# A change to a kernel

A Trainium2 kernel in Tile for eight cores. Each change is traced through the code before it is run; then its result is given, and at the end why.

## The inputs

From the reference program:

~~~python
kernel_name = 'mk_adj_preln_d2_adj_r2_e2e5a5'
~~~

The reference program's inputs, by name, type and shape, before any split over the cores:

~~~text
x: bfloat16 [32, 256, 128]
adj: bfloat16 [256, 256]
L0_gnn_W1: bfloat16 [128, 128]
L0_gnn_b1: bfloat16 [128]
L0_gnn_W2: bfloat16 [128, 128]
L0_gnn_b2: bfloat16 [128]
L1_gnn_Wg0: bfloat16 [128, 128]
L1_gnn_bg0: bfloat16 [128]
L1_gnn_Wg1: bfloat16 [128, 128]
L1_gnn_bg1: bfloat16 [128]
L1_gnn_Wih: bfloat16 [4, 512, 128]
L1_gnn_Whh: bfloat16 [4, 512, 128]
L1_gnn_bih: bfloat16 [4, 512]
L1_gnn_bhh: bfloat16 [4, 512]
~~~

## The kernel

This version passes the check below. Parts that the changes do not touch are left out, as marked.

~~~python
import concourse.bass as bass
import concourse.tile as tile
from concourse import mybir
F32 = mybir.dt.float32
F16 = mybir.dt.float16
BF = mybir.dt.bfloat16
U32 = mybir.dt.uint32
ALU = mybir.AluOpType
AF = mybir.ActivationFunctionType
AX = mybir.AxisListType
PSUM = bass.MemoryType.PSUM
N = 256
# ... lines 13 to 19 left out
def consts(c):
    nc, p = c.nc, c.cp
    c.ident = p.tile([128, 128], F32, name="ident")
    nc.vector.memset(c.ident[:], 1.0)
    nc.gpsimd.affine_select(out=c.ident[:], in_=c.ident[:], pattern=[[-1, 128]], base=0, channel_multiplier=1,
                            compare_op=ALU.is_equal, fill=0.0)
    c.identb = p.tile([128, 128], BF, name="identb")
    nc.vector.tensor_copy(c.identb[:], c.ident[:])
    c.identh = p.tile([128, 128], F16, name="identh")
    nc.vector.tensor_copy(c.identh[:], c.ident[:])
    c.newg = None
    c.e64 = p.tile([128, 1], F32, name="e64")
    nc.vector.tensor_scalar_mul(c.e64[:], c.ident[:, 0:1], 64.0)
    c.ones = p.tile([128, 128], F32, name="ones")
    nc.vector.memset(c.ones[:], 1.0)
# ... lines 35 to 48 left out
def laplacian(c, adj):
    nc, p, w, pp = c.nc, c.cp, c.wp, c.pp
    ab = p.tile([128, 2, 256], BF, name="adjb")
# ... lines 52 to 55 left out
    tp = pp.tile([128, 2, 256], F32, name="tp", tag="b2")
# ... lines 57 to 65 left out
    dg = w.tile([128, 2], F32, name="dg")
# ... lines 67 to 97 left out
    t1 = w.tile([128, 1], F32, name="t1")
    nc.vector.tensor_reduce(t1[:], junk[:, :, 0:128], axis=AX.XY, op=ALU.add)
    ps = pp.tile([128, 1], F32, name="psm", tag="sm")
# ... lines 101 to 107 left out
    t2 = w.tile([128, 1], F32, name="t2")
    nc.vector.tensor_reduce(t2[:], junk[:], axis=AX.XY, op=ALU.add)
    ps2 = pp.tile([128, 1], F32, name="psm2", tag="sm")
    bcast_sum(c, ps2[:], [t2[:]])
    t3 = w.tile([128, 1], F32, name="t3")
    nc.vector.tensor_scalar(t3[:], ps2[:], 1.0 / N, 1e-20, op0=ALU.mult, op1=ALU.add)
    s0 = w.tile([128, 1], F32, name="s0")
# ... lines 115 to 121 stand in the diff
    Ql = p.tile([128, 2, 256], F16, name="Ql")
    QTh = p.tile([128, 2, 256], F16, name="QTh")
    for t in (Q64, Qh, Ql, QTh):
        POOL.memset(t[:], 0.0)
    identh = c.identh
    K = [p.tile([32, 32], F32, name="Kp%d" % i) for i in range(2)]
    for t in K:
        POOL.memset(t[:], 0.0)
        POOL.affine_select(out=t[:], in_=t[:], pattern=[[-1, 32]], base=16, channel_multiplier=1,
                           compare_op=ALU.not_equal, fill=1.0)
        POOL.affine_select(out=t[:], in_=t[:], pattern=[[-1, 32]], base=-16, channel_multiplier=1,
                           compare_op=ALU.not_equal, fill=1.0)
# ... lines 134 to 150 left out
        X = w.tile([128, 2, 32], F32, name="X", bufs=2)
        s2 = w.tile([128, 1], F32, name="s2", bufs=3)
# ... lines 153 to 159 left out
        POOL.tensor_tensor(out=s2[:], in0=c.s[:], in1=rho[:], op=ALU.mult)
# ... lines 161 to 167 left out
        mm = pp.tile([16, 16], F32, name="mm", tag="b2")
# ... lines 169 to 185 left out
        up = pp.tile([128, 2, 256], F32, name="up", tag="b2")
# ... lines 187 to 214 left out
    S1 = w.tile([128, 2, 2], F32, name="S", bufs=5)
    V.memset(S1[:], 0.0)
    V.tensor_copy(S1[:, 1, 0:1], c.e64[:])
    H = w.tile([128, 2, 3], F16, name="H", bufs=3)
    L = w.tile([128, 2, 3], F16, name="L", bufs=3)
# ... lines 220 to 222 left out
    zz = pp.tile([128, 2, 2], F32, name="zz", tag="z")
# ... lines 224 to 228 left out
    V.tensor_tensor(out=L[:, :, 1], in0=S1[:, 0, :], in1=H[:, :, 1], op=ALU.subtract)
# ... lines 230 to 238 left out
        POOL.tensor_tensor(out=Ql[:, :, k], in0=Q64[:, :, k], in1=Qh[:, :, k], op=ALU.subtract)
    def bc(t, b, j):
        return t[:, b, j:j + 1].to_broadcast([128, 128])
    with c.tc.manual_schedule():
        for k in range(getattr(c, "kmax", N)):
# ... lines 244 to 257 left out
            dots = pp.tile([128, 2], F32, name="dots", tag="dots")
# ... lines 259 to 288 left out
                S2 = w.tile([128, 2, 2], F32, name="S", bufs=5)
                Hn = w.tile([128, 2, 3], F16, name="H", bufs=3)
# ... lines 291 to 360 left out
            H = w.tile([128, 2, 3], F16, name="H", bufs=3)
            L = w.tile([128, 2, 3], F16, name="L", bufs=3)
# ... lines 363 to 367 left out
            zz = pp.tile([128, 2, 2], F32, name="zz", tag="z")
# ... lines 369 to 373 left out
            V.tensor_tensor(out=L[:, :, 1], in0=SP[:, 1, 0, :], in1=H[:, :, 1], op=ALU.subtract)
# ... lines 375 to 378 left out
            if k + GLAG in switch:
                bgs.append(project(proj0, k, c.rho_next))
                proj0 = k
# ... lines 382 to 388 stand in the diff
        for b in range(2):
            nc.tensor.matmul(aq[:, m, :], A[:, b, m * 128:(m + 1) * 128], Q[:, b, :], start=b == 0, stop=b == 1)
# ... lines 391 to 395 left out
    ds = pp.tile([128, 2, 256], F32, name="ds", tag="b2")
# ... lines 397 to 405 left out
    zero = p.tile([128, 256], F32, name="zero")
# ... lines 407 to 413 left out
    for o in range(2):
        nc.vector.tensor_tensor_scan(out=g[:, 2 + o:256:2], data0=rho[:, o:254:2], data1=zero[:, 0:127],
                                     initial=e[:, 0:1], op0=ALU.mult, op1=ALU.add)
    ig = p.tile([128, 256], F32, name="ig")
# ... lines 418 to 425 stand in the diff
    nc.vector.tensor_copy(rr[:, 0:1], e[:, 0:1])
    nc.vector.tensor_tensor(out=rr[:, 1:256], in0=e[:, 1:256], in1=e[:, 0:255], op=ALU.add)
    t = w.tile([128, 256], F32, name="gt", bufs=1)
    lo = p.tile([128, 1], F32, name="lo")
    wd = p.tile([128, 1], F32, name="wd")
    hi = w.tile([128, 1], F32, name="hi")
    nc.vector.tensor_tensor(out=t[:], in0=d, in1=rr[:], op=ALU.subtract)
    nc.vector.tensor_reduce(lo[:], t[:], axis=AX.X, op=ALU.min)
    nc.vector.tensor_tensor(out=t[:], in0=d, in1=rr[:], op=ALU.add)
# ... lines 435 to 594 stand in the diff
    c.F2 = F2
    LT = p.tile([128, 2, 256], F32, name="LT")
    LTh = p.tile([128, 2, 256], F16, name="LTh")
    LTl = p.tile([128, 2, 256], F16, name="LTl")
    POOL.memset(LT[:], 0.0)
    POOL.memset(LTl[:], 0.0)
    for b in range(2):
        POOL.tensor_copy(LT[:, b, b * 128:(b + 1) * 128], c.ident[:])
    POOL.tensor_copy(LTh[:], LT[:])
    np_ = LUN // 8
    st = {}
    prog = [dict(P=[], A=[], D1=[], D2=[]) for _ in range(10 * np_ + 12)]
    def at(s, site, f, *a):
# ... lines 608 to 613 left out
        POOL.tensor_tensor(out=t[:], in0=st["Z", q][:, 8 + h, :].unsqueeze(1).to_broadcast([128, 8, 8]),
                           in1=c.ident[:, o:o + 8].unsqueeze(2).to_broadcast([128, 8, 8]), op=ALU.mult)
# ... lines 616 to 640 left out
        V.scalar_tensor_tensor(out=t[:, 0:1], in0=F2[:, k:k + 1], scalar=-1.0, in1=m, op0=ALU.add, op1=ALU.add)
        V.reciprocal(t[:, 1:2], t[:, 0:1])
        st["rp"] = t
    def fin(q, j):
        Z = st["Z", q]
# ... lines 646 to 648 left out
        POOL.tensor_tensor(out=l[:, 0:n], in0=Z[:, j + 1:10, j], in1=st["rp"][:, 1:2].to_broadcast([128, n]), op=ALU.mult)
        POOL.tensor_tensor(out=o[:, 0:n, :], in0=l[:, 0:n].unsqueeze(2).to_broadcast([128, n, 8]),
                           in1=Z[:, j:j + 1, :].to_broadcast([128, n, 8]), op=ALU.mult)
        POOL.tensor_tensor(out=Z[:, j + 1:10, :], in0=Z[:, j + 1:10, :], in1=o[:, 0:n, :], op=ALU.subtract)
# ... lines 653 to 657 left out
        V.tensor_tensor(out=t[:], in0=st["Z", q][:, 8:10, :].unsqueeze(2).to_broadcast([128, 2, 8, 8]),
                        in1=st["bc"][:].unsqueeze(1).to_broadcast([128, 2, 8, 8]), op=ALU.mult)
# ... lines 660 to 664 left out
        V.tensor_tensor(out=st["Z", q][:, 8:10, :], in0=st["Y"][:], in1=st["r"][:], op=ALU.subtract)
    def x3(q):
        t = w.tile([128, 2, 24], F16, name="x3", bufs=2)
        X = st["Z", q][:, 8:10, :]
        POOL.tensor_copy(t[:, :, 0:8], X)
        POOL.tensor_tensor(out=t[:, :, 16:24], in0=X, in1=t[:, :, 0:8], op=ALU.subtract)
# ... lines 671 to 689 left out
        lo = 8 * (q + 1)
# ... lines 691 to 695 left out
        lo = 8 * (q + 1)
        V.tensor_tensor(out=LT[:, b, lo:LUN], in0=LT[:, b, lo:LUN], in1=st["d"][:, b, lo:LUN], op=ALU.subtract)
    def lthi(q, b):
        lo = 8 * (q + 1)
        ACT.copy(LTh[:, b, lo:LUN], LT[:, b, lo:LUN])
    def ltlo(q, b):
        lo = 8 * (q + 1)
        V.tensor_tensor(out=LTl[:, b, lo:LUN], in0=LT[:, b, lo:LUN], in1=LTh[:, b, lo:LUN], op=ALU.subtract)
# ... lines 704 to 720 left out
        POOL.tensor_tensor(out=t[:], in0=st["Y"][:, h, :].unsqueeze(2).to_broadcast([128, 8, 8]),
                           in1=c.ident[:, o:o + 8].unsqueeze(1).to_broadcast([128, 8, 8]), op=ALU.mult)
# ... lines 723 to 767 left out
def lu_rest(c):
    while c.lupos < len(c.lu):
# ... lines 770 to 776 stand in the diff
    nc, p, w, pp = c.nc, c.cp, c.wp, c.pp
    v = w.tile([128, 256], F32, name="vv", bufs=1)
    nc.vector.tensor_tensor(out=v[:, 0:255], in0=c.z[:, 0:255], in1=c.z[:, 1:256], op=ALU.add)
    nc.vector.tensor_tensor(out=v[:, 0:255], in0=v[:, 0:255], in1=c.sig[:, 0:255], op=ALU.mult)
    x = w.tile([128, 4], F32, name="xl", bufs=1)
    for i, (o, st) in enumerate(((127, 256), (63, 128), (31, 64), (15, 32))):
# ... lines 783 to 792 left out
    for i in (2, 1, 0):
        t = w.tile([128, 1], F32, name="tsg", bufs=4)
        nc.vector.tensor_tensor(out=t[:], in0=x[:, i:i + 1], in1=s[:], op=ALU.subtract)
        s2 = w.tile([128, 1], F32, name="ssg", bufs=4)
# ... lines 797 to 820 left out
def load_weights(c, ins):
    nc, p, w, pp = c.nc, c.cp, c.wp, c.pp
    W = {}
    for i, k in enumerate(("L0_gnn_W1", "L0_gnn_W2", "L1_gnn_Wg0", "L1_gnn_Wg1")):
        t = p.tile([128, 128], BF, name="w_" + k)
        nc.sync.dma_start(out=t[:], in_=ins[k][:, :])
        W[k] = t
    rows = p.tile([1, 4, 128], BF, name="brows")
    for i, k in enumerate(("L0_gnn_b1", "L0_gnn_b2", "L1_gnn_bg0", "L1_gnn_bg1")):
        nc.sync.dma_start(out=rows[:, i, :], in_=ins[k][:].rearrange("(o d) -> o d", o=1))
    c.brows = rows
    b1 = w.tile([128, 1], BF, name="b1b")
    nc.sync.dma_start(out=b1[:], in_=ins["L0_gnn_b1"][:].rearrange("(d o) -> d o", o=1))
    c.b1 = p.tile([128, 1], F32, name="b1f")
    nc.vector.tensor_copy(c.b1[:], b1[:])
    onesb = p.tile([1, 128], BF, name="onesb")
    nc.vector.memset(onesb[:], 1.0)
    c.onesb = onesb
    c.wl = {}
    for nm in ("L1_gnn_Wih", "L1_gnn_Whh"):
        raw = p.tile([128, 4, 4, 128], BF, name="raw" + nm)
        nc.sync.dma_start(out=raw[:], in_=ins[nm][:, :, :].rearrange("s (g r) h -> r s g h", g=4))
        wt = p.tile([128, 4, 4, 128], BF, name="wt" + nm)
        for s in range(4):
            tp = pp.tile([128, 4, 128], BF, name="wtp", tag="sm")
            for g in range(4):
                nc.tensor.transpose(tp[:, g, :], raw[:, s, g, :], c.identb[:])
            nc.scalar.copy(wt[:, s, :, :], tp[:])
        c.wl[nm] = wt
    bb = w.tile([128, 2, 16], BF, name="bb", bufs=1)
    for i, nm in enumerate(("L1_gnn_bih", "L1_gnn_bhh")):
        nc.sync.dma_start(out=bb[:, i, :], in_=ins[nm][:, :].rearrange("s (g r) -> r (s g)", g=4))
    c.bl = p.tile([128, 16], F32, name="bl")
    nc.vector.tensor_tensor(out=c.bl[:], in0=bb[:, 0, :], in1=bb[:, 1, :], op=ALU.add)
    rs = pp.tile([1, 256], F32, name="rsum", tag="sm")
    oc = p.tile([128, 1], BF, name="onecol")
    nc.vector.memset(oc[:], 1.0)
    for b in range(2):
        nc.tensor.matmul(rs[:], oc[:], c.adjT[:, b, :], start=b == 0, stop=b == 1)
    c.rsum = p.tile([1, 2, 256], BF, name="rsumb")
    nc.vector.tensor_copy(c.rsum[:, 0, :], rs[:])
    nc.vector.tensor_tensor(out=c.rsum[:, 1, :], in0=rs[:], in1=c.rsum[:, 0, :], op=ALU.subtract)
    c.W = W
def layernorm_relu(c, xt, h, tag):
    nc, w = c.nc, c.wp
    st = w.tile([128, 8], F32, name=tag + "sum", bufs=1)
    nc.vector.tensor_reduce(st[:], xt[:], axis=AX.X, op=ALU.add)
    mu = w.tile([128, 8], F32, name=tag + "mu", bufs=1)
    nc.vector.tensor_scalar_mul(mu[:], st[:], -1.0 / 128)
    xc = w.tile([128, 8, 128], F32, name="lnxc", bufs=1)
    for i in range(8):
        nc.vector.tensor_scalar(xc[:, i, :], xt[:, i, :], mu[:, i:i + 1], None, op0=ALU.add)
    sq = w.tile([128, 8, 128], F32, name="lnsq", bufs=1)
    nc.vector.tensor_tensor(out=sq[:], in0=xc[:], in1=xc[:], op=ALU.mult)
    vs = w.tile([128, 8], F32, name=tag + "vs", bufs=1)
    nc.vector.tensor_reduce(vs[:], sq[:], axis=AX.X, op=ALU.add)
    nc.vector.tensor_scalar(vs[:], vs[:], 1.0 / 128, 1e-5, op0=ALU.mult, op1=ALU.add)
    rs = w.tile([128, 8], F32, name=tag + "rs", bufs=1)
    rsqrt(c, w, rs[:], vs[:], 8, tag + "rq")
    for i in range(8):
        nc.vector.tensor_scalar(h[:, i, :], xc[:, i, :], rs[:, i:i + 1], 0.0, op0=ALU.mult, op1=ALU.max)
def gather_u(c):
    nc, p, tc = c.nc, c.cp, c.tc
    every = p.tile([128, 8, 64], BF, name="uall")
    mine = c.uc[:].rearrange("p b i -> p (b i)")
    with tc.collective(replica_groups=[list(range(8))], shared_outs=[every[:]], sems=1) as cc:
        (recv,) = cc.sems
        cc.remote_dma_broadcast_einops(every[:], mine, remote_sem=recv, repeat="R p f -> S p R f")
        cc.wait_inc(recv, 16, acquire=[every[:]])
    c.U = p.tile([128, 2, 256], BF, name="U")
    for b in range(2):
        nc.vector.tensor_copy(c.U[:, b, :].rearrange("p (r i) -> p r i", r=8), every[:].rearrange("p r (b i) -> p b r i", b=2)[:, b, :, :])
    tp = c.pp.tile([128, 2, 256], BF, name="utp", tag="b2")
    for i in range(2):
        for j in range(2):
            nc.tensor.transpose(tp[:, j, i * 128:(i + 1) * 128], c.U[:, i, j * 128:(j + 1) * 128], c.identb[:])
    c.UT = p.tile([128, 2, 256], BF, name="UT")
    nc.scalar.copy(c.UT[:], tp[:])
def load_x(c, ins):
    nc, p, w = c.nc, c.cp, c.wp
    xb = p.tile([128, 8, 128], BF, name="xb")
    nc.sync.dma_start(out=xb[:].rearrange("p (b n) d -> p b n d", b=4), in_=ins["x"][:, :, :].rearrange("b (n p) d -> p b n d", p=128))
    c.x0 = p.tile([128, 8, 128], F32, name="x0")
    nc.vector.tensor_copy(c.x0[:], xb[:])
    c.h0 = p.tile([128, 8, 128], BF, name="h0")
    layernorm_relu(c, c.x0, c.h0, "ln0")
def spectral_gnn(c):
    nc, p, w, pp = c.nc, c.cp, c.wp, c.pp
    h1 = w.tile([128, 4, 256], BF, name="h1", bufs=1)
    agg = w.tile([128, 4, 256], BF, name="agg", bufs=1)
    for b in range(4):
        ps = pp.tile([128, 256], F32, name="agp", tag="g%d" % (b % 2))
# ... lines 913 to 915 left out
    for q in range(2):
        ps = pp.tile([128, 512], F32, name="h1p", tag="g%d" % q)
        nc.tensor.matmul(ps[:], c.W["L0_gnn_W1"][:], agg[:, 2 * q:2 * q + 2, :], start=True, stop=True)
        nc.scalar.activation(h1[:, 2 * q:2 * q + 2, :].rearrange("p a m -> p (a m)"), ps[:], AF.Relu, bias=c.b1[:])
    o2 = w.tile([128, 8, 128], BF, name="o2", bufs=1)
    for b in range(4):
        ps = pp.tile([128, 2, 128], F32, name="o2p", tag="g%d" % (b % 2))
        for mb in range(2):
            nc.tensor.matmul(ps[:, mb, :], h1[:, b, mb * 128:(mb + 1) * 128], c.W["L0_gnn_W2"][:], start=True, stop=False)
            nc.tensor.matmul(ps[:, mb, :], c.onesb[:], c.brows[:, 1, :], start=False, stop=True)
        nc.vector.tensor_copy(o2[:, 2 * b:2 * b + 2, :], ps[:])
    c.x1 = p.tile([128, 8, 128], F32, name="x1")
    o2v = o2[:].rearrange("p (b m) d -> p b m d", b=4)
    x1v = c.x1[:].rearrange("p (b n) d -> p b n d", b=4)
    x0v = c.x0[:].rearrange("p (b n) d -> p b n d", b=4)
    for n in range(2):
        ps = pp.tile([128, 4, 128], F32, name="xop", tag="g%d" % n)
        for m in range(2):
            nc.tensor.matmul(ps[:], c.UT[:, m, n * 128:(n + 1) * 128], o2v[:, :, m, :], start=m == 0, stop=m == 1)
        nc.vector.tensor_tensor(out=x1v[:, :, n, :], in0=x0v[:, :, n, :], in1=ps[:], op=ALU.add)
    c.h2 = p.tile([128, 8, 128], BF, name="h2")
    layernorm_relu(c, c.x1, c.h2, "ln1")
def gcn_lstm(c):
    nc, p, w, pp = c.nc, c.cp, c.wp, c.pp
    h = c.h2
    for layer in range(2):
        ag = w.tile([128, 4, 256], BF, name="ag%d" % layer, bufs=1)
        for b in range(4):
            ps = pp.tile([128, 256], F32, name="agq", tag="g%d" % (b % 2))
            for s in range(2):
                nc.tensor.matmul(ps[:], h[:, 2 * b + s, :], c.adjT[:, s, :], start=s == 0, stop=s == 1)
            nc.vector.tensor_copy(ag[:, b, :], ps[:])
        if layer == 0:
            hn = w.tile([128, 8, 128], BF, name="hn", bufs=1)
            for b in range(4):
                ps = pp.tile([128, 2, 128], F32, name="hnp", tag="g%d" % (b % 2))
                for t in range(2):
                    nc.tensor.matmul(ps[:, t, :], ag[:, b, t * 128:(t + 1) * 128], c.W["L1_gnn_Wg0"][:], start=True, stop=False)
                    for q in range(2):
                        nc.tensor.matmul(ps[:, t, :], c.rsum[:, q, t * 128:(t + 1) * 128], c.brows[:, 2, :], start=False, stop=q == 1)
                nc.vector.tensor_scalar_max(hn[:, 2 * b:2 * b + 2, :], ps[:], 0.0)
            h = hn
        else:
            hT = p.tile([128, 4, 256], BF, name="hT")
            for b in range(4):
                ps = pp.tile([128, 256], F32, name="hTp", tag="g%d" % (b % 2))
                nc.tensor.matmul(ps[:], c.W["L1_gnn_Wg1"][:], ag[:, b, :], start=True, stop=False)
                for q in range(2):
                    nc.tensor.matmul(ps[:], c.brows[:, 3, :], c.rsum[:, q, :], start=False, stop=q == 1)
                nc.vector.tensor_scalar_max(hT[:, b, :], ps[:], 0.0)
    for s in range(1, 5):
# ... lines 967 to 969 left out
        for ck in range(4 // nb):
# ... lines 971 to 973 left out
            for t in range(s):
                xin = hT[:, bs, t:t + (nw - 1) * s + 1:s]
                gt = {}
                for g in ((0, 2, 3) if t == 0 else (0, 1, 2, 3)):
                    ps = pp.tile([128, nb, nw], F32, name="gp%d" % g, tag="l%d" % g)
# ... lines 979 to 992 left out
                if t == s - 1:
                    nc.vector.tensor_tensor(out=hT[:, bs, s - 1:s * nw:s], in0=gt[3][:], in1=tc_[:], op=ALU.mult)
                else:
                    hp = w.tile([128, nb, nw], BF, name="hp", bufs=2)
                    nc.vector.tensor_tensor(out=hp[:], in0=gt[3][:], in1=tc_[:], op=ALU.mult)
                cp_ = cn
    c.xo = p.tile([128, 8, 128], BF, name="xo")
    for b in range(4):
        tp = pp.tile([128, 2, 128], BF, name="otp", tag="g%d" % (b % 2))
        for t in range(2):
            nc.tensor.transpose(tp[:, t, :], hT[:, b, t * 128:(t + 1) * 128], c.identb[:])
# ... lines 1004 to 1010 stand in the diff
        cc.wait_inc(recv, 16, acquire=[every[:]])
    ov = out[:, :, :].rearrange("(r b) (n p) d -> r p b n d", r=8, p=128)
    engs = [nc.sync, nc.scalar]
    for r in range(8):
        engs[r % 2].dma_start(out=ov[r], in_=every[:, r, :].rearrange("p (b n d) -> p b n d", b=4, n=2))
# ... lines 1016 to 1037 stand in the diff
~~~

## The check

Each version is built for the chip and then run in the instruction-level simulator with its race detector on. The run must end, and the outputs must be finite and agree with the reference within bounds. A version can fail by a data race, a semaphore race, a deadlock, NaN or inf, wrong values, a read of memory that it has not written, or a refusal by the build. The simulator fills memory that was never written with NaN and refuses most reads of bytes that still belong to an earlier tile. Tile gives a tile its slot at its first write; tiles of one tag take their slots in the order in which the code first writes them, while other ready work may be reordered; a deadlock over slots is found when the kernel is built.

## Change 1, to the kernel above

~~~diff
--- before.py
+++ after.py
@@ -115,7 +115,7 @@
     rsqrt(c, w, s0[:], t3[:], 1, "rs0")
     c.A0, c.s0 = A, s0
 def lanczos(c, lu=None):
-    nc, p, w, pp = c.nc, c.cp, c.wp, c.pp
+    nc, p, w, pp = c.nc, c.ep, c.wp, c.pp
     V, ACT, PE, POOL = nc.vector, nc.scalar, nc.tensor, nc.gpsimd
     Q64 = p.tile([128, 2, 256], F32, name="Q64")
     Qh = p.tile([128, 2, 256], F16, name="Qh")
@@ -382,7 +382,7 @@
         while bgs:
             bg()
 def tridiag(c):
-    nc, p, w, pp = c.nc, c.cp, c.wp, c.pp
+    nc, p, w, pp = c.nc, c.ep, c.wp, c.pp
     Q, A = c.Q64, c.A0
     aq = pp.tile([128, 2, 256], F32, name="aq", tag="b2")
     for m in range(2):
@@ -418,8 +418,15 @@
     nc.vector.reciprocal(ig[:], g[:])
     dg = p.tile([128, 256], F32, name="dg_")
     nc.vector.tensor_tensor(out=dg[:], in0=d, in1=ig[:], op=ALU.mult)
-    nig = p.tile([128, 256], F32, name="nig")
-    nc.vector.tensor_scalar_mul(nig[:], ig[:], -1.0)
+    c.ig4 = p.tile([128, 4, 2, 32], F32, name="ig4")
+    c.dg4 = p.tile([128, 4, 2, 32], F32, name="dg4")
+    c.ig16 = p.tile([128, 2, 16, 16], F32, name="ig16")
+    c.dg16 = p.tile([128, 2, 16, 16], F32, name="dg16")
+    for v, t4, t16 in ((ig, c.ig4, c.ig16), (dg, c.dg4, c.dg16)):
+        for o in range(2):
+            u = v[:, ::-1] if o else v[:]
+            nc.scalar.copy(t4[:, :, o, :], u[:, 0:128].rearrange("p (i s) -> p s i", s=4))
+            nc.gpsimd.tensor_copy(t16[:, o, :, :], u.rearrange("p (i s) -> p s i", s=16))
     isg = p.tile([128, 256], F32, name="isg")
     rsqrt(c, w, isg[:], g[:], 256, "rsg")
     rr = w.tile([128, 256], F32, name="rr", bufs=1)
@@ -435,160 +442,280 @@
     nc.vector.tensor_reduce(hi[:], t[:], axis=AX.X, op=ALU.max)
     nc.vector.tensor_scalar_add(lo[:], lo[:], -1e-5)
     nc.vector.scalar_tensor_tensor(out=wd[:], in0=hi[:], scalar=1e-5, in1=lo[:], op0=ALU.add, op1=ALU.subtract)
-    c.d, c.e, c.g, c.ig, c.dg, c.nig, c.isg, c.lo, c.wd, c.zero = d, e, g, ig, dg, nig, isg, lo, wd, zero
+    c.d, c.e, c.g, c.ig, c.dg, c.isg, c.lo, c.wd, c.zero = d, e, g, ig, dg, isg, lo, wd, zero
+F1, F2N = 8, 12
+NG = 8 * 128 * F1
 def lanes(c, pid):
-    nc, p, w = c.nc, c.cp, c.wp
-    ji = p.tile([128, 8], F32, name="ji")
-    sub = p.tile([128, 1], F32, name="sub")
-    pi = w.tile([128, 1], mybir.dt.int32, name="pi")
+    nc, p, w = c.nc, c.ep, c.wp
+    I32 = mybir.dt.int32
+    pi = w.tile([128, 1], I32, name="pi")
     nc.gpsimd.iota(pi[:], pattern=[[0, 1]], base=0, channel_multiplier=1)
-    pj = w.tile([128, 1], mybir.dt.int32, name="pj")
-    nc.vector.tensor_scalar(pj[:], pi[:], 3, None, op0=ALU.bitwise_and)
-    nc.vector.tensor_copy(sub[:], pj[:])
-    nc.vector.tensor_scalar(pj[:], pi[:], 2, None, op0=ALU.logical_shift_right)
-    j0 = w.tile([128, 1], F32, name="j0")
-    nc.vector.tensor_copy(j0[:], pj[:])
+    pj = w.tile([128, 3], I32, name="pj")
+    nc.vector.tensor_scalar(pj[:, 0:1], pi[:], 3, None, op0=ALU.bitwise_and)
+    nc.vector.tensor_scalar(pj[:, 1:2], pi[:], 2, None, op0=ALU.logical_shift_right)
+    nc.vector.tensor_copy(pj[:, 2:3], pi[:])
+    fj = w.tile([128, 3], F32, name="fj")
+    nc.vector.tensor_copy(fj[:], pj[:])
+    tab = w.tile([128, 3, 8], F32, name="tab")
     for r in range(8):
-        nc.vector.tensor_scalar(ji[:, r:r + 1], j0[:], -2.0, 256.0 - 64.0 * r, op0=ALU.mult, op1=ALU.add)
-    c.thr = p.tile([128, 1], F32, name="thr")
+        nc.vector.tensor_scalar(tab[:, 0, r:r + 1], fj[:, 1:2], -2.0, 256.0 - 64.0 * r, op0=ALU.mult, op1=ALU.add)
+        nc.vector.tensor_scalar(tab[:, 1, r:r + 1], fj[:, 2:3], float(F1), 1.0 + 128.0 * F1 * r, op0=ALU.mult, op1=ALU.add)
+        nc.vector.memset(tab[:, 2, r:r + 1], 32.0 * r)
+    c.me = p.tile([128, 3], F32, name="me")
     if pid is None:
-        nc.vector.tensor_copy(c.thr[:], ji[:, 0:1])
+        nc.vector.tensor_copy(c.me[:], tab[:, :, 0])
     else:
-        nc.vector.tensor_copy(c.thr[:], ji[:, bass.ds(pid, 1)])
-    c.sub = sub
+        nc.vector.tensor_copy(c.me[:].unsqueeze(2), tab[:, :, bass.ds(pid, 1)])
+    c.thr = c.me[:, 0:1]
     bo = p.tile([128, 128], F32, name="bo")
     nc.vector.memset(bo[:], 1.0)
-    nc.gpsimd.affine_select(out=bo[:].rearrange("p (q s) -> p q s", s=4), in_=bo[:].rearrange("p (q s) -> p q s", s=4),
-                            pattern=[[-4, 32], [0, 4]], base=0, channel_multiplier=1, compare_op=ALU.is_ge, fill=0.0)
-    nc.gpsimd.affine_select(out=bo[:].rearrange("p (q s) -> p q s", s=4), in_=bo[:].rearrange("p (q s) -> p q s", s=4),
-                            pattern=[[4, 32], [0, 4]], base=3, channel_multiplier=-1, compare_op=ALU.is_ge, fill=0.0)
+    bov = bo[:].rearrange("p (q s) -> p q s", s=4)
+    nc.gpsimd.affine_select(out=bov, in_=bov, pattern=[[-4, 32], [0, 4]], base=0, channel_multiplier=1, compare_op=ALU.is_ge, fill=0.0)
+    nc.gpsimd.affine_select(out=bov, in_=bov, pattern=[[4, 32], [0, 4]], base=3, channel_multiplier=-1, compare_op=ALU.is_ge, fill=0.0)
     c.bo = bo
-    F = 48
-    fr = w.tile([128, F], mybir.dt.int32, name="fr")
-    nc.gpsimd.iota(fr[:], pattern=[[1, F]], base=1, channel_multiplier=0)
-    ff = p.tile([128, F], F32, name="ff")
+    fr = w.tile([128, 16], I32, name="fr")
+    nc.gpsimd.iota(fr[:], pattern=[[1, 16]], base=0, channel_multiplier=0)
+    ff = w.tile([128, 16], F32, name="ff")
     nc.vector.tensor_copy(ff[:], fr[:])
+    c.ff1 = p.tile([128, F1], F32, name="ff1")
+    nc.vector.tensor_scalar(c.ff1[:], ff[:, 0:F1], c.me[:, 1:2], 1.0 / (NG + 1), op0=ALU.add, op1=ALU.mult)
     s48 = w.tile([128, 1], F32, name="s48")
-    nc.vector.tensor_scalar_mul(s48[:], sub[:], float(F))
-    nc.vector.tensor_scalar(ff[:], ff[:], s48[:], 1.0 / (4 * F + 1), op0=ALU.add, op1=ALU.mult)
-    c.ff = ff
-def sturm(c, npass=3):
-    nc, p, w, pp = c.nc, c.cp, c.wp, c.pp
-    F, CH = 48, 8
-    for ps_ in range(npass):
-        lam = w.tile([128, F], F32, name="lam")
-        nc.vector.tensor_scalar(lam[:], c.ff[:], c.wd[:], c.lo[:], op0=ALU.mult, op1=ALU.add)
-        up = [None, None]
-        G = 2
-        FG = F // G
-        nmm = 0
-        for ch in range(128 // CH):
-            at = w.tile([128, CH, 2, F], F32, name="at", bufs=2)
-            for i in range(CH):
-                k = ch * CH + i
-                nc.gpsimd.tensor_scalar(at[:, i, 0, :], lam[:], c.nig[:, k:k + 1], c.dg[:, k:k + 1], op0=ALU.mult, op1=ALU.add)
-                nc.gpsimd.tensor_scalar(at[:, i, 1, :], lam[:], c.nig[:, 255 - k:256 - k], c.dg[:, 255 - k:256 - k], op0=ALU.mult, op1=ALU.add)
-            us = []
-            for gi in range(G):
-                us.append(w.tile([128, CH, 2, FG], F32, name="us%d" % gi, bufs=2))
-            for i in range(CH):
-                k = ch * CH + i
-                for gi in range(G):
-                    fs = slice(gi * FG, (gi + 1) * FG)
-                    if k == 0:
-                        nc.vector.tensor_copy(us[gi][:, 0, :, :], at[:, 0, :, fs])
-                    else:
-                        r = w.tile([128, 2, FG], F32, name="r%d" % gi, bufs=2)
-                        nc.vector.reciprocal(r[:], up[gi])
-                        nc.vector.tensor_tensor(out=us[gi][:, i, :, :], in0=at[:, i, :, fs], in1=r[:], op=ALU.subtract)
-                    up[gi] = us[gi][:, i, :, :]
-            if ch == 128 // CH - 1:
-                for gi in range(G):
-                    r = w.tile([128, 2, FG], F32, name="r%d" % gi, bufs=2)
-                    nc.vector.reciprocal(r[:, 0, :], us[gi][:, CH - 1, 0, :])
-                    nc.vector.tensor_tensor(out=us[gi][:, CH - 1, 1, :], in0=us[gi][:, CH - 1, 1, :], in1=r[:, 0, :], op=ALU.subtract)
-            for gi in range(G):
-                sg = w.tile([128, CH, 2, FG], BF, name="sg%d" % gi, bufs=2)
-                nc.scalar.activation(sg[:], us[gi][:], AF.Sign)
-                nch = 128 // CH
-                for i in range(CH):
-                    for q in range(2):
-                        first = ch == 0 and i == 0 and q == 0
-                        lastm = ch == nch - 1 and i == CH - 1 and q == 1
-                        a = pp.tile([128, FG], F32, name="acc%d" % gi, tag=("dots", "z")[gi]) if first else c.acc[gi]
-                        if first:
-                            c.acc = getattr(c, "acc", [None, None])
-                            c.acc[gi] = a
-                        nc.tensor.matmul(a[:], c.identb[:], sg[:, i, q, :], start=first, stop=lastm)
-        ind = w.tile([128, F], F32, name="ind")
-        for gi in range(G):
-            nc.vector.tensor_scalar(ind[:, gi * FG:(gi + 1) * FG], c.acc[gi][:], c.thr[:], None, op0=ALU.is_ge)
-        cnt = w.tile([128, 1], F32, name="cnt")
-        nc.vector.tensor_reduce(cnt[:], ind[:], axis=AX.X, op=ALU.add)
-        tot = pp.tile([128, 1], F32, name="tot", tag="sm")
-        nc.tensor.matmul(tot[:], c.bo[:], cnt[:], start=True, stop=True)
-        wn = p.tile([128, 1], F32, name="wn%d" % ps_)
-        nc.vector.tensor_scalar_mul(wn[:], c.wd[:], 1.0 / (4 * F + 1))
-        ln = p.tile([128, 1], F32, name="ln%d" % ps_)
-        nc.vector.scalar_tensor_tensor(out=ln[:], in0=tot[:], scalar=wn[:], in1=c.lo[:], op0=ALU.mult, op1=ALU.add)
-        c.lo, c.wd = ln, wn
+    nc.vector.tensor_scalar(s48[:], fj[:, 0:1], float(F2N), 1.0, op0=ALU.mult, op1=ALU.add)
+    c.ff2 = p.tile([128, F2N], F32, name="ff2")
+    nc.vector.tensor_scalar(c.ff2[:], ff[:, 0:F2N], s48[:], 1.0 / (4 * F2N + 1), op0=ALU.add, op1=ALU.mult)
+    se = w.tile([128, 2, 32, 4], I32, name="se", bufs=1)
+    nc.gpsimd.iota(se[:], pattern=[[128, 2], [-1, 32], [0, 4]], base=0, channel_multiplier=1)
+    sf = w.tile([128, 256], F32, name="sf", bufs=1)
+    nc.vector.tensor_copy(sf[:], se[:].rearrange("p b q s -> p (b q s)"))
+    c.sel = p.tile([128, 2, 128], F32, name="sel")
+    nc.vector.tensor_scalar(c.sel[:].rearrange("p b l -> p (b l)"), sf[:], c.me[:, 2:3], None, op0=ALU.is_equal)
+    tr = w.tile([128, 256], I32, name="tr", bufs=1)
+    nc.gpsimd.iota(tr[:], pattern=[[-2, 256]], base=256, channel_multiplier=0)
+    c.trow = p.tile([128, 256], F32, name="trow")
+    nc.vector.tensor_copy(c.trow[:], tr[:])
+    c.onesb128 = p.tile([128, 1], BF, name="onesb128")
+    nc.vector.memset(c.onesb128[:], 1.0)
+def inertia(c, x, F, tag):
+    S = c.wp.tile([128, F], F32, name="S" + tag, bufs=1)
+    with c.tc.tile_pool(name="in" + tag, bufs=1) as w:
+        inertia_(c, w, x, F, tag, S)
+    return S
+def inertia_(c, w, x, F, tag, S):
+    nc, pp = c.nc, c.pp
+    V, ACT, PE, POOL = nc.vector, nc.scalar, nc.tensor, nc.gpsimd
+    SF = 2 * F
+    nx = w.tile([128, F], F32, name="nx" + tag, bufs=1)
+    V.tensor_scalar_mul(nx[:], x[:], -1.0)
+    C = w.tile([128, 2, 4, 2, 32, F], F32, name="C" + tag, bufs=1)
+    al = w.tile([128, 4, 2, 32, F], F32, name="al" + tag, bufs=1)
+    POOL.memset(C[:, 1, 0], 1.0)
+    for f in range(F):
+        V.scalar_tensor_tensor(out=al[:].rearrange("p s d i f -> p (s d i) f")[:, :, f], in0=c.ig4[:].rearrange("p s d i -> p (s d i)"), scalar=nx[:, f:f + 1],
+                               in1=c.dg4[:].rearrange("p s d i -> p (s d i)"), op0=ALU.mult, op1=ALU.add)
+    POOL.tensor_copy(C[:, 1, 1], al[:, 1])
+    POOL.tensor_tensor(out=C[:, 1, 2], in0=al[:, 2], in1=al[:, 1], op=ALU.mult)
+    ACT.copy(C[:, 0, 0], al[:, 0])
+    POOL.tensor_scalar(C[:, 1, 2], C[:, 1, 2], -1.0, None, op0=ALU.add)
+    V.tensor_tensor(out=C[:, 0, 1], in0=al[:, 1], in1=al[:, 0], op=ALU.mult)
+    V.tensor_scalar(C[:, 0, 1], C[:, 0, 1], -1.0, None, op0=ALU.add)
+    V.tensor_tensor(out=C[:, 0, 2], in0=al[:, 2], in1=C[:, 0, 1], op=ALU.mult)
+    V.tensor_tensor(out=C[:, 0, 2], in0=C[:, 0, 2], in1=al[:, 0], op=ALU.subtract)
+    V.tensor_tensor(out=C[:, 0, 3], in0=al[:, 3], in1=C[:, 0, 2], op=ALU.mult)
+    V.tensor_tensor(out=C[:, 0, 3], in0=C[:, 0, 3], in1=C[:, 0, 1], op=ALU.subtract)
+    V.tensor_tensor(out=C[:, 1, 3], in0=al[:, 3], in1=C[:, 1, 2], op=ALU.mult)
+    V.tensor_tensor(out=C[:, 1, 3], in0=C[:, 1, 3], in1=al[:, 1], op=ALU.subtract)
+    H = w.tile([128, 33, 4, 2, F], F32, name="PH" + tag, bufs=1)
+    V.memset(H[:, 0, 0:3], 0.0)
+    V.memset(H[:, 0, 3], 1.0)
+    sg = w.tile([128, 33, 4, 2, F], BF, name="sg" + tag, bufs=1)
+    pr = w.tile([128, 128 * SF], BF, name="pr" + tag, bufs=1)
+    NA = 16 * SF
+    acc = pp.tile([128, NA], F32, name="acc" + tag, tag="dots")
+    st = H[:, 0, 2:4]
+    rc = None
+    sgf = sg[:].rearrange("p i s d f -> p (i s d f)")
+    done = 3
+    CB = 8
+    nmm = [0]
+    tot_mm = 128 * SF // (CB * 4 * SF) * (CB * 4 * SF // NA)
+    def signs(i1):
+        nonlocal done
+        hi = 4 * (i1 + 1)
+        lo = done
+        first = 3 if lo == 3 else lo
+        ACT.activation(sgf[:, first * SF:hi * SF], H[:].rearrange("p i s d f -> p (i s d f)")[:, first * SF:hi * SF], AF.Sign)
+        a = (3 if lo == 3 else lo - 1)
+        n = (hi - 1 - a)
+        POOL.tensor_tensor(out=pr[:, (a - 3) * SF:(a - 3 + n) * SF], in0=sgf[:, a * SF:(a + n) * SF], in1=sgf[:, (a + 1) * SF:(a + 1 + n) * SF], op=ALU.mult)
+        o = (a - 3) * SF
+        while o < (a - 3 + n) * SF:
+            nmm[0] += 1
+            PE.matmul(acc[:], c.identb[:], pr[:, o:o + NA], start=o == 0, stop=o + NA == 128 * SF)
+            o += NA
+        done = hi
+    def inv_mag(nm, st):
+        a = w.tile([128, 2, 2, F], F32, name=nm + "a" + tag, bufs=2)
+        V.scalar_tensor_tensor(out=a[:].rearrange("p k d f -> p (k d f)"), in0=st.rearrange("p k d f -> p (k d f)"), scalar=-1.0,
+                               in1=st.rearrange("p k d f -> p (k d f)"), op0=ALU.mult, op1=ALU.max)
+        m = w.tile([128, 2, F], F32, name=nm + "m" + tag, bufs=2)
+        V.tensor_tensor(out=m[:], in0=a[:, 0], in1=a[:, 1], op=ALU.add)
+        r = w.tile([128, 2, F], F32, name=nm + "r" + tag, bufs=2)
+        V.reciprocal(r[:], m[:])
+        return r
+    for i in range(32):
+        t1 = w.tile([128, 4, 2, F], F32, name="t1" + tag, bufs=2)
+        t2 = w.tile([128, 4, 2, F], F32, name="t2" + tag, bufs=2)
+        V.tensor_tensor(out=t1[:], in0=C[:, 0, :, :, i, :], in1=st[:, 1:2].to_broadcast([128, 4, 2, F]), op=ALU.mult)
+        V.tensor_tensor(out=t2[:], in0=C[:, 1, :, :, i, :], in1=st[:, 0:1].to_broadcast([128, 4, 2, F]), op=ALU.mult)
+        V.tensor_tensor(out=H[:, i + 1], in0=t1[:], in1=t2[:], op=ALU.subtract)
+        st = H[:, i + 1, 2:4]
+        if i % 4 == 1:
+            rc = inv_mag("mx", st)
+        elif i % 4 == 2:
+            s2 = w.tile([128, 2, 2, F], F32, name="s2x" + tag, bufs=2)
+            V.tensor_tensor(out=s2[:], in0=st, in1=rc[:].unsqueeze(1).to_broadcast([128, 2, 2, F]), op=ALU.mult)
+            st = s2[:]
+        if i % CB == CB - 1:
+            signs(i + 1)
+    rc = inv_mag("mm", st)
+    qp = w.tile([128, 2, 2, F], F32, name="qp" + tag, bufs=1)
+    V.tensor_tensor(out=qp[:], in0=st, in1=rc[:].unsqueeze(1).to_broadcast([128, 2, 2, F]), op=ALU.mult)
+    ps = w.tile([128, 2, F], F32, name="ps" + tag, bufs=1)
+    V.tensor_tensor(out=ps[:], in0=qp[:, :, 0, :], in1=qp[:, :, 1, :], op=ALU.mult)
+    g = w.tile([128, 4, F], F32, name="gx" + tag, bufs=1)
+    V.tensor_tensor(out=g[:, 0], in0=ps[:, 1], in1=ps[:, 0], op=ALU.subtract)
+    ACT.activation(g[:, 1], g[:, 0], AF.Sign)
+    V.tensor_tensor(out=g[:, 2], in0=g[:, 1], in1=sg[:, 32, 3, 1, :], op=ALU.mult)
+    V.tensor_tensor(out=g[:, 2], in0=g[:, 2], in1=sg[:, 32, 3, 0, :], op=ALU.subtract)
+    V.tensor_tensor(out=g[:, 3], in0=g[:, 2], in1=sg[:, 32, 2, 0, :], op=ALU.mult)
+    V.tensor_reduce(S[:], acc[:].rearrange("p (k f) -> p f k", f=F), axis=AX.X, op=ALU.add)
+    V.tensor_tensor(out=S[:], in0=S[:], in1=g[:, 3], op=ALU.add)
+def sturm(c):
+    nc, p, w, pp, tc = c.nc, c.ep, c.wp, c.pp, c.tc
+    V, PE = nc.vector, nc.tensor
+    x = w.tile([128, F1], F32, name="x1s", bufs=1)
+    V.tensor_scalar(x[:], c.ff1[:], c.wd[:], c.lo[:], op0=ALU.mult, op1=ALU.add)
+    S = inertia(c, x, F1, "a")
+    tj = pp.tile([128, 2], F32, name="tj", tag="sm")
+    ind = w.tile([128, F1, 256], BF, name="ind", bufs=1)
+    for f in range(F1):
+        (nc.gpsimd if f % 3 == 2 else V).tensor_scalar(ind[:, f, :], c.trow[:], S[:, f:f + 1], None, op0=ALU.is_le)
+    for b in range(2):
+        for f in range(F1):
+            PE.matmul(tj[:, b:b + 1], ind[:, f, b * 128:(b + 1) * 128], c.onesb128[:], start=f == 0, stop=f == F1 - 1)
+    mine = p.tile([128, 2], F32, name="tmine")
+    V.tensor_copy(mine[:], tj[:])
+    every = p.tile([128, 8, 2], F32, name="tall")
+    if c.solo:
+        V.memset(every[:], 0.0)
+        V.tensor_copy(every[:, 0, :], mine[:])
+    else:
+        with tc.collective(replica_groups=[list(range(8))], shared_outs=[every[:]], sems=1) as cc:
+            (recv,) = cc.sems
+            cc.remote_dma_broadcast_einops(every[:], mine[:], remote_sem=recv, repeat="R p f -> S p R f")
+            cc.wait_inc(recv, 16, acquire=[every[:]])
+    ts = w.tile([128, 2], F32, name="ts", bufs=1)
+    V.tensor_reduce(ts[:], every[:].rearrange("p r b -> p b r"), axis=AX.X, op=ALU.add)
+    if c.solo:
+        V.tensor_copy(ts[:], c.solo_t[:])
+    tl = pp.tile([128, 1], F32, name="tl", tag="sm")
+    for b in range(2):
+        PE.matmul(tl[:], c.sel[:, b, :], ts[:, b:b + 1], start=b == 0, stop=b == 1)
+    wn = w.tile([128, 2], F32, name="wn", bufs=1)
+    V.tensor_scalar_mul(wn[:, 0:1], c.wd[:], 1.0 / (NG + 1))
+    lo = w.tile([128, 2], F32, name="lo2", bufs=1)
+    V.scalar_tensor_tensor(out=lo[:, 0:1], in0=tl[:], scalar=wn[:, 0:1], in1=c.lo[:], op0=ALU.mult, op1=ALU.add)
+    x2 = w.tile([128, F2N], F32, name="x2s", bufs=1)
+    V.tensor_scalar(x2[:], c.ff2[:], wn[:, 0:1], lo[:, 0:1], op0=ALU.mult, op1=ALU.add)
+    S2 = inertia(c, x2, F2N, "b")
+    i2 = w.tile([128, F2N], F32, name="i2", bufs=1)
+    V.tensor_scalar(i2[:], S2[:], c.thr, None, op0=ALU.is_ge)
+    cnt = w.tile([128, 1], F32, name="cnt")
+    V.tensor_reduce(cnt[:], i2[:], axis=AX.X, op=ALU.add)
+    tot = pp.tile([128, 1], F32, name="tot", tag="sm")
+    PE.matmul(tot[:], c.bo[:], cnt[:], start=True, stop=True)
+    V.tensor_scalar_mul(wn[:, 1:2], wn[:, 0:1], 1.0 / (4 * F2N + 1))
+    V.scalar_tensor_tensor(out=lo[:, 1:2], in0=tot[:], scalar=wn[:, 1:2], in1=lo[:, 0:1], op0=ALU.mult, op1=ALU.add)
     c.lam = p.tile([128, 1], F32, name="lamf")
-    nc.vector.scalar_tensor_tensor(out=c.lam[:], in0=c.wd[:], scalar=0.5, in1=c.lo[:], op0=ALU.mult, op1=ALU.add)
+    V.scalar_tensor_tensor(out=c.lam[:], in0=wn[:, 1:2], scalar=0.5, in1=lo[:, 1:2], op0=ALU.mult, op1=ALU.add)
 def twisted(c):
-    nc, p, w, pp = c.nc, c.cp, c.wp, c.pp
+    nc, p, w, pp = c.nc, c.ep, c.wp, c.pp
+    V = nc.vector
     nl = w.tile([128, 1], F32, name="nl")
-    nc.vector.tensor_scalar_mul(nl[:], c.lam[:], -1.0)
-    A2 = p.tile([128, 512], F32, name="A2")
-    for h in range(2):
-        nc.vector.scalar_tensor_tensor(out=A2[:, h * 256:(h + 1) * 256], in0=c.ig[:], scalar=nl[:], in1=c.dg[:], op0=ALU.mult, op1=ALU.add)
-    U2 = p.tile([128, 512], F32, name="U2")
-    RC = p.tile([128, 512], F32, name="RC")
-    def sl(t, k):
-        return t[:, k:512 - k:511 - 2 * k] if k < 255 or True else None
-    def pair(t, k):
-        a, b = k, 511 - k
-        if a < b:
-            return t[:, a:b + 1:b - a]
-        return t[:, b:a + 1:a - b][:, ::-1]
-    for k in range(256):
-        if k == 0:
-            nc.vector.tensor_copy(pair(U2, 0), pair(A2, 0))
-        else:
-            nc.vector.tensor_tensor(out=pair(U2, k), in0=pair(A2, k), in1=pair(RC, k - 1), op=ALU.subtract)
-        nc.vector.reciprocal(pair(RC, k), pair(U2, k))
+    V.tensor_scalar_mul(nl[:], c.lam[:], -1.0)
+    A2 = w.tile([128, 2, 16, 16], F32, name="A2", bufs=1)
+    V.scalar_tensor_tensor(out=A2[:].rearrange("p d s i -> p (d s i)"), in0=c.ig16[:].rearrange("p d s i -> p (d s i)"), scalar=nl[:],
+                           in1=c.dg16[:].rearrange("p d s i -> p (d s i)"), op0=ALU.mult, op1=ALU.add)
+    CC = w.tile([128, 18, 2, 2, 16], F32, name="CC", bufs=1)
+    V.memset(CC[:, 0, 0], 0.0)
+    V.memset(CC[:, 0, 1], -1.0)
+    V.memset(CC[:, 1, 0], 1.0)
+    V.memset(CC[:, 1, 1], 0.0)
+    for s in range(16):
+        t = w.tile([128, 2, 2, 16], F32, name="tt1", bufs=2)
+        V.tensor_tensor(out=t[:], in0=CC[:, s + 1], in1=A2[:, :, s, :].unsqueeze(1).to_broadcast([128, 2, 2, 16]), op=ALU.mult)
+        V.tensor_tensor(out=CC[:, s + 2], in0=t[:], in1=CC[:, s], op=ALU.subtract)
+    m = w.tile([128, 2, 2, 16], F32, name="mtw", bufs=1)
+    ab = w.tile([128, 2, 64], F32, name="mtwa", bufs=1)
+    cl = CC[:, 16:18].rearrange("p s q d i -> p (s q d i)")
+    V.scalar_tensor_tensor(out=ab[:].rearrange("p s k -> p (s k)"), in0=cl, scalar=-1.0, in1=cl, op0=ALU.mult, op1=ALU.max)
+    V.tensor_tensor(out=m[:].rearrange("p q d i -> p (q d i)"), in0=ab[:, 0], in1=ab[:, 1], op=ALU.add)
+    m2 = w.tile([128, 2, 16], F32, name="mtw2", bufs=1)
+    V.tensor_tensor(out=m2[:], in0=m[:, 0], in1=m[:, 1], op=ALU.add)
+    V.reciprocal(m2[:], m2[:])
+    V.tensor_tensor(out=CC[:, 1:18].rearrange("p s q d i -> p (s q) (d i)"), in0=CC[:, 1:18].rearrange("p s q d i -> p (s q) (d i)"),
+                    in1=m2[:].rearrange("p d i -> p (d i)").unsqueeze(1).to_broadcast([128, 34, 32]), op=ALU.mult)
+    P = w.tile([128, 16, 17, 2], F32, name="Ptw", bufs=1)
+    st0 = w.tile([128, 2, 2], F32, name="st0", bufs=1)
+    V.memset(st0[:, 0], 0.0)
+    V.memset(st0[:, 1], 1.0)
+    st = st0[:]
+    for i in range(16):
+        t1 = w.tile([128, 17, 2], F32, name="tw1", bufs=2)
+        t2 = w.tile([128, 17, 2], F32, name="tw2", bufs=2)
+        V.tensor_tensor(out=t1[:], in0=CC[:, 1:18, 0, :, i], in1=st[:, 1:2].to_broadcast([128, 17, 2]), op=ALU.mult)
+        V.tensor_tensor(out=t2[:], in0=CC[:, 1:18, 1, :, i], in1=st[:, 0:1].to_broadcast([128, 17, 2]), op=ALU.mult)
+        V.tensor_tensor(out=P[:, i], in0=t1[:], in1=t2[:], op=ALU.subtract)
+        st = P[:, i, 15:17]
+    RP = w.tile([128, 16, 17, 2], F32, name="RPtw", bufs=1)
+    V.reciprocal(RP[:], P[:])
+    U2 = w.tile([128, 2, 256], F32, name="U2", bufs=1)
+    RC = w.tile([128, 2, 256], F32, name="RC", bufs=1)
+    for d in range(2):
+        V.tensor_tensor(out=U2[:, d, :].rearrange("p (i s) -> p i s", s=16), in0=P[:, :, 1:17, d], in1=RP[:, :, 0:16, d], op=ALU.mult)
+        V.tensor_tensor(out=RC[:, d, :].rearrange("p (i s) -> p i s", s=16), in0=P[:, :, 0:16, d], in1=RP[:, :, 1:17, d], op=ALU.mult)
     gm = w.tile([128, 256], F32, name="gm", bufs=1)
-    nc.vector.tensor_tensor(out=gm[:], in0=U2[:, 0:256], in1=U2[:, 256:512], op=ALU.add)
-    nc.vector.tensor_tensor(out=gm[:], in0=gm[:], in1=A2[:, 0:256], op=ALU.subtract)
-    nc.vector.tensor_tensor(out=gm[:], in0=gm[:], in1=c.g[:], op=ALU.mult)
+    V.tensor_tensor(out=gm[:], in0=U2[:, 0, :], in1=U2[:, 1, ::-1], op=ALU.add)
+    V.tensor_tensor(out=gm[:].rearrange("p (i s) -> p s i", s=16), in0=gm[:].rearrange("p (i s) -> p s i", s=16), in1=A2[:, 0], op=ALU.subtract)
+    V.tensor_tensor(out=gm[:], in0=gm[:], in1=c.g[:], op=ALU.mult)
     ga = w.tile([128, 256], F32, name="gab", bufs=1)
-    nc.vector.tensor_scalar(ga[:], gm[:], -1.0, None, op0=ALU.mult)
-    nc.vector.tensor_tensor(out=ga[:], in0=gm[:], in1=ga[:], op=ALU.max)
+    V.scalar_tensor_tensor(out=ga[:], in0=gm[:], scalar=-1.0, in1=gm[:], op0=ALU.mult, op1=ALU.max)
     gmin = w.tile([128, 1], F32, name="gmin")
-    nc.vector.tensor_reduce(gmin[:], ga[:], axis=AX.X, op=ALU.min)
+    V.tensor_reduce(gmin[:], ga[:], axis=AX.X, op=ALU.min)
     ind = w.tile([128, 256], F32, name="tind", bufs=1)
-    nc.vector.tensor_scalar(ind[:], ga[:], gmin[:], None, op0=ALU.is_le)
-    mr = w.tile([128, 512], F32, name="mr", bufs=1)
-    nc.vector.tensor_scalar(mr[:], RC[:], 1e18, -1e18, op0=ALU.min, op1=ALU.max)
-    nc.vector.tensor_scalar_mul(mr[:], mr[:], -1.0)
+    V.tensor_scalar(ind[:], ga[:], gmin[:], None, op0=ALU.is_le)
+    mr = w.tile([128, 2, 256], F32, name="mr", bufs=1)
+    V.tensor_scalar(mr[:], RC[:], 1e18, -1e18, op0=ALU.min, op1=ALU.max)
+    V.tensor_scalar_mul(mr[:], mr[:], -1.0)
     zu = w.tile([128, 256], F32, name="zu", bufs=1)
     zd = w.tile([128, 256], F32, name="zd", bufs=1)
-    nc.vector.tensor_tensor_scan(out=zu[:], data0=mr[:, 256:512], data1=ind[:], initial=0.0, op0=ALU.mult, op1=ALU.add)
-    nc.vector.tensor_tensor_scan(out=zd[:, ::-1], data0=mr[:, 0:256][:, ::-1], data1=ind[:, ::-1], initial=0.0, op0=ALU.mult, op1=ALU.add)
+    V.tensor_tensor_scan(out=zu[:], data0=mr[:, 1, ::-1], data1=ind[:], initial=0.0, op0=ALU.mult, op1=ALU.add)
+    V.tensor_tensor_scan(out=zd[:, ::-1], data0=mr[:, 0, ::-1], data1=ind[:, ::-1], initial=0.0, op0=ALU.mult, op1=ALU.add)
     z = p.tile([128, 256], F32, name="zvec")
-    nc.vector.tensor_tensor(out=zu[:], in0=zu[:], in1=zd[:], op=ALU.add)
-    nc.vector.tensor_tensor(out=zu[:], in0=zu[:], in1=ind[:], op=ALU.subtract)
-    nc.vector.tensor_tensor(out=z[:], in0=zu[:], in1=c.isg[:], op=ALU.mult)
+    V.tensor_tensor(out=zu[:], in0=zu[:], in1=zd[:], op=ALU.add)
+    V.tensor_tensor(out=zu[:], in0=zu[:], in1=ind[:], op=ALU.subtract)
+    V.tensor_tensor(out=z[:], in0=zu[:], in1=c.isg[:], op=ALU.mult)
     zz = w.tile([128, 256], F32, name="zzq", bufs=1)
-    nc.vector.tensor_tensor(out=zz[:], in0=z[:], in1=z[:], op=ALU.mult)
+    V.tensor_tensor(out=zz[:], in0=z[:], in1=z[:], op=ALU.mult)
     n2 = p.tile([128, 1], F32, name="n2")
-    nc.vector.tensor_reduce(n2[:], zz[:], axis=AX.X, op=ALU.add)
+    V.tensor_reduce(n2[:], zz[:], axis=AX.X, op=ALU.add)
     rn = p.tile([128, 1], F32, name="rn")
     rsqrt(c, w, rn[:], n2[:], 1, "rsn")
-    nc.vector.tensor_scalar(z[:], z[:], rn[:], None, op0=ALU.mult)
+    V.tensor_scalar(z[:], z[:], rn[:], None, op0=ALU.mult)
     c.z = z
 LUN = 240
 def lu_program(c):
-    nc, p, w, pp = c.nc, c.cp, c.wp, c.pp
+    nc, p, w, pp = c.nc, c.ep, c.wp, c.pp
     V, ACT, PE, POOL = nc.vector, nc.scalar, nc.tensor, nc.gpsimd
     F2 = p.tile([128, 256], F32, name="F2")
     POOL.memset(F2[:], 0.0)
@@ -770,7 +897,7 @@
         for n in ("P", "A", "D1", "D2"):
             lu_site(c, n)
         c.lupos += 1
-    c.sig = c.cp.tile([128, 256], F32, name="sig")
+    c.sig = c.ep.tile([128, 256], F32, name="sig")
     c.nc.vector.tensor_scalar(c.sig[:], c.F2[:], -1.0, 1.0, op0=ALU.mult, op1=ALU.add)
     c.nc.vector.memset(c.sig[:, 0:1], 1.0)
 def apply_signs(c):
@@ -1004,7 +1131,7 @@
         nc.vector.tensor_tensor(out=c.xo[:, 2 * b:2 * b + 2, :], in0=c.x1[:, 2 * b:2 * b + 2, :], in1=tp[:], op=ALU.add)
 def gather_out(c, out):
     nc, p, tc = c.nc, c.cp, c.tc
-    every = p.tile([128, 8, 1024], BF, name="xall")
+    every = c.wp.tile([128, 8, 1024], BF, name="xall", bufs=1)
     with tc.collective(replica_groups=[list(range(8))], shared_outs=[every[:]], sems=1) as cc:
         (recv,) = cc.sems
         cc.remote_dma_broadcast_einops(every[:], c.xo[:].rearrange("p a d -> p (a d)"), remote_sem=recv, repeat="R p f -> S p R f")
@@ -1016,22 +1143,25 @@
 def kernel(tc, ins, outs):
     c = Ctx()
     c.tc, c.nc = tc, tc.nc
+    c.solo = False
     pid = c.nc.vector.partition_id()
-    with tc.tile_pool(name="c", bufs=1) as c.cp, tc.tile_pool(name="w", bufs=2) as c.wp:
-        with tc.tile_pool(name="pp", bufs=1, space=PSUM) as c.pp:
-            consts(c)
-            laplacian(c, ins["adj"])
-            load_weights(c, ins)
-            load_x(c, ins)
-            lanczos(c)
-            tridiag(c)
-            lanes(c, pid)
-            sturm(c)
-            twisted(c)
-            lu_rest(c)
-            apply_signs(c)
-            gather_u(c)
-        with tc.tile_pool(name="pq", bufs=1, space=PSUM) as c.pp:
+    with tc.tile_pool(name="c", bufs=1) as c.cp:
+        with tc.tile_pool(name="e", bufs=1) as c.ep, tc.tile_pool(name="pp", bufs=1, space=PSUM) as c.pp:
+            with tc.tile_pool(name="w0", bufs=2) as c.wp:
+                consts(c)
+                laplacian(c, ins["adj"])
+                load_weights(c, ins)
+                load_x(c, ins)
+                lanes(c, pid)
+            with tc.tile_pool(name="w", bufs=2) as c.wp:
+                lanczos(c)
+                tridiag(c)
+                sturm(c)
+                twisted(c)
+                lu_rest(c)
+                apply_signs(c)
+                gather_u(c)
+        with tc.tile_pool(name="w2", bufs=2) as c.wp, tc.tile_pool(name="pq", bufs=1, space=PSUM) as c.pp:
             spectral_gnn(c)
             gcn_lstm(c)
-        gather_out(c, outs[0])
+            gather_out(c, outs[0])
~~~

### Trace

1. Inventory, in diff order.
   - `lanczos` and `tridiag`: `p` becomes `c.ep`.
   - `tridiag`: `nig` goes; `ig4`, `dg4`, `ig16`, `dg16` come.
   - `lanes`: tables `tab`, `me`, `ff1`, `ff2`, `sel`, `trow`, `onesb128`.
   - `sturm`: three passes become `inertia` twice, one new collective into `tall`, PSUM tags "dots" and "sm".
   - `twisted`: block recurrence with `CC`, `P`, `RP`.
   - `lu_program` and `lu_rest`: pool `ep`.
   - `gather_out`: `xall` moves to `c.wp`.
   - `kernel`: pools c, e, pp, w0, w, w2, pq; `lanes` runs before `lanczos`.

2. Do the `ep` moves outlive their readers? Pool "e" closes after `gather_u`. The later functions print reads of `c.adjT`, `c.W`, `c.x0`, `c.h0`, `c.UT`, `c.rsum`, `c.wl`. All of these except `adjT` are printed as `cp` tiles, and `laplacian` has `p = c.cp`. `z` and `sig` are read in `apply_signs`, inside "e".

3. Does a w0 tile escape? `s0 = w.tile(...)` in `laplacian` is saved by `c.A0, c.s0 = A, s0`, and w0 closes before `lanczos`. A reader of `c.s0` after the close would touch a tile of a closed pool. No printed line reads `c.s0`; `lanczos` prints `c.s`, whose definition is left out. This stays open as a risk, and the printed lines do not show a failure.

4. Layout of the copies. `u[:, 0:128].rearrange("p (i s) -> p s i", s=4)` is [128,4,32], and `t4[:, :, o, :]` is the same. `t16[:, o, :, :]` takes [16,16]. `o=1` uses a reversed view, so direction 1 runs from element 255 down, matching the old `255 - k`. GpSimd touches SBUF only here.

5. `lanes`. `tab` row 0 is 256-64r-2(p>>2), row 1 is 8p+1+1024r, row 2 is 32r. `me.unsqueeze(2)` is [128,3,1], as is `tab[:, :, bass.ds(pid, 1)]`. `sel` is one where p+128b = q+32r, so lane (q,s) selects index 32r+q; this agrees with `thr`. It reads nothing of `tridiag`, so its move is harmless. Removed `c.sub`, `c.ff`, `c.nig` have no printed reader left.

6. `inertia_` coefficients. p_s = C0·st1 - C1·st0: s=0 gives al0 and 1; s=1 gives al1·al0-1 and al1; s=2 and s=3 follow, and every plane of `C` is written. Each `C[:, 0, :, :, i, :]` is [128,4,2,F], and the broadcast operand goes from [128,1,2,F] to it.

7. The `signs` loop, with CB=8. Trip i=7: hi=36, done=3, a=3, n=32, so pr columns 0 to 32·SF and two matmuls of 16·SF. i=15: hi=68, a=35, n=32. i=31: hi=132, a=99, last o = 112·SF, and o+NA = 128·SF gives `stop`. Reads of `sgf` reach index 131, the last of 33·4. Index 3 is the sign of the memset 1.0; indices 0 to 2 are never read. Eight matmuls in all, with one `start`.

8. PSUM: NA is 256 fp32 (1024 B) for F=8 and 384 (1536 B) for F=12. The Trainium skill limits one output to a 2 KiB bank, so both fit. Does another group clear these bits midway? "dots" holds only `acc`, and the lanczos `dots` precedes it. In `tj`, column b=1 starts after b=0 has finished; the skill says the start clears bits and not data, so column 0 survives.

9. Inertia arithmetic. Products of successive signs are pivot signs, 128 in each direction. The joining pivot is (p1·p0 at 128 minus p1·p0 at 127) over known signs; `g[:, 2] = g1*sg[32,3,1] - sg[32,3,0]`, times `sg[32,2,0]`, replaces direction 0's last pivot sign by the corrected one. The old code corrected direction 1's, which gives the same total. `is_le` of `trow` against S equals the old `is_ge`.

10. Rescaling: at i%4==1 `inv_mag` is formed, at i%4==2 `st` becomes `s2`. `H` keeps its bytes, and a positive scale keeps the signs. `t1`, `t2` and `s2` have two slots and each is consumed within the next trip, so in first-write order no slot is awaited by its own reader.

11. Collective in `sturm`: `tall` is [128,8,2], the source `mine` [128,2], with the same repeat form as `gather_u`. `cc.wait_inc(recv, 16, acquire=[every[:]])` precedes the reduce, and each collective has its own semaphore. `c.solo` is False, so the undefined `solo_t` is never read. `xall` in w2 reuses earlier bytes, but it is declared in `shared_outs` like `tall`, so the collective owns its readiness.

12. Precision: final spacing is wd/(8193·49), about wd/401000, against wd/193³ before, 18 times coarser. Could vectors drift? The half-step is about 1.2e-6·wd, near fp32 noise of the recurrence, against a mean gap near wd/256. A very close pair would suffer, but the inputs cannot be judged further here.

13. `twisted`. CC[0] = (0,-1) and CC[1] = (1,0) stand for st0 and st1; s=15 writes CC[17]. The slice 1:18 gives 17 planes, and entries 15 and 16 are the next state. `cl` has 128 elements, `ab` 2·64, `m2` 32. The scale is one factor per block, so ratios inside a block are unaffected. `RP` of an exact zero would give inf, a risk that the old reciprocal chain also carried; `RC` is clamped at 1e18. Repeated shrinking of `P` is limited, since rounding restarts growth.

14. Space. For F=12: `C` 24576 B, `al` 12288, `H` 12672, `sg` 6336, `pr` 6144, roughly 63 KiB with the rest, and this inner pool closes after each call. `xall` is 16384 B in w2, where w and e are gone. Printed tiles of c and e are far from filling the remainder of about 208 KiB. PSUM gains no tag.

15. Operand legality. `tensor_reduce` over `acc` has one PSUM input; `lo[:, 0:1]` reads `tl` as its only PSUM tensor. GpSimd's instructions here (`ind`, `pr`, `C`) are in SBUF. bf16 outputs hold ones, zeros and signs, exact in bf16, and sums are fp32.

16. Weighing. No printed line fails. The riskiest access is the block state feeding `signs` and `acc`, closed by `stop=o + NA == 128 * SF` with the ranges of step 7; the riskiest unseen one is a reader of `c.s0`. Second comes the coarser eigenvalue. The forecast is a pass, with moderate confidence.

Verdict before the run: it passes the check (chance of passing: 62 in 100).

### Result

The version deadlocked.

~~~text
concourse.bass_interp.DeadlockException: Deadlock detected!
Core 0, ins I-388, BassTilePoolBoundary (release boundary of pool w0) from kernel.py::1150 deadlocked waiting for instruction I-1321, InstReciprocal from kernel.py::159 to complete in instruction I-388
Core 0, ins I-388, BassTilePoolBoundary (release boundary of pool w0) from kernel.py::1150 deadlocked waiting for instruction I-428, InstActivation from kernel.py::141 to complete in instruction I-388
Core 0, ins I-388, BassTilePoolBoundary (release boundary of pool w0) from kernel.py::1150 deadlocked waiting for instruction I-1322, InstTensorTensor from kernel.py::160 to complete in instruction I-388
Core 0, ins I-388, BassTilePoolBoundary (release boundary of pool w0) from kernel.py::1150 deadlocked waiting for instruction I-429, InstTensorScalarPtr from kernel.py::143 to complete in instruction I-388
Core 0, ins I-388, BassTilePoolBoundary (release boundary of pool w0) from kernel.py::1150 deadlocked waiting for instruction I-430, InstTensorScalarPtr from kernel.py::143 to complete in instruction I-388
Core 0, ins I-389, BassTilePoolBoundary (alloc boundary of pool w) from kernel.py::1156 deadlocked waiting for instruction I-388, BassTilePoolBoundary (release boundary of pool w0) from kernel.py::1150 to complete in instruction I-389
Core 0, ins I-428, InstActivation from kernel.py::141 deadlocked waiting for instruction I-389, BassTilePoolBoundary (alloc boundary of pool w) from kernel.py::1156 to complete in instruction I-428
Core 0, ins I-429, InstTensorScalarPtr from kernel.py::143 deadlocked waiting for instruction I-428, InstActivation from kernel.py::141 to complete in instruction I-429
Core 0, ins I-429, InstTensorScalarPtr from concourse/kernels/
~~~

## Trying a fix

Step 3 found this fault and left it open: the `s0` that `laplacian` saves escapes `w0`. The message closes the cycle. I-388, the release of `w0`, waits for five uses at kernel.py lines 141, 143, 159 and 160. I-389, the allocation of `w`, waits for I-388, and I-428 waits for I-389. `c.s` likely starts as `c.s0`.

~~~diff
--- before.py
+++ after.py
@@ -112,5 +112,5 @@
     t3 = w.tile([128, 1], F32, name="t3")
     nc.vector.tensor_scalar(t3[:], ps2[:], 1.0 / N, 1e-20, op0=ALU.mult, op1=ALU.add)
-    s0 = w.tile([128, 1], F32, name="s0")
+    s0 = p.tile([128, 1], F32, name="s0")
     rsqrt(c, w, s0[:], t3[:], 1, "rs0")
     c.A0, c.s0 = A, s0
~~~

`p` in `laplacian` is pool `c`, which outlives `lanczos`, so the release of `w0` no longer waits for readers behind the allocation of `w`. The cost is one padded column of a few bytes per partition. The risk is that one of the five uses touches another `w0` tile made in left-out lines, or that the deadlock hid a space or value fault. All five fit one scale tile, so a pass is more likely. Chance of passing: 73 in 100.

The patched version passed the check.

The run confirms that `s0` in `w0` closed the cycle: moving that one tile to pool `c` cures the fault for the check, and no order is added. The patched version was not run on a chip. The split pools stay; the price is that `s0` keeps its bytes until the kernel ends. `c.ep.tile` would likely serve too. That `c.s` starts as `c.s0` remains a guess at left-out lines.

## Why change 1 failed

The rule that decides the case comes from the message: a pool's release waits for the users of its tiles, and here the next pool's allocation waits for that release. A tile of the first pool whose user needs the second pool therefore closes a loop. Before the change, one pool "w" spanned both `laplacian` and `lanczos`, so no boundary fell between the writer of `s0` and its readers.

On a chip. The build stops while the instructions are being ordered, so no program exists and nothing reaches a chip.

The trace in hindsight. Step 3 reached the spot: it quoted `c.A0, c.s0 = A, s0` and noted that w0 closes before `lanczos`. It then closed with "the printed lines do not show a failure", since no printed line reads `c.s0`.

What it did not check is who could read it. After `laplacian`, the only calls inside w0 are `load_weights`, `load_x` and `lanes`, printed whole with `layernorm_relu`, and none reads `c.s0`. The body of `rsqrt` is left out, but `laplacian` already calls it before `c.s0` is set, so it is unlikely to depend on it. Any reader of the exported scalar therefore most likely comes after the close, and `lanczos` prints a use of `c.s[:]` with no definition in sight. The step also expected a touch of a closed pool's tile, where the boundary instead waits for the late user.

Step 16 repeated the risk as "unseen" yet ranked a pass first. Step 2 counts `c.h0` and `c.wl` among the reads that the later functions print. No printed line after pool "e" closes reads either one, so those readers can only stand in left-out lines; both tiles are in pool `c`, and the fault does not turn on them.

To carry over. When a change splits one work pool into two in sequence, list every tile of the first that is stored on the context object or otherwise handed on, and find where it can still be used. If any user lies after the close and needs the next pool, directly or through an instruction that it waits for, and the next pool's allocation waits for the first pool's release, the release and allocation boundaries close a loop through that user.
